# A change to a kernel

A Trainium2 kernel in raw Bass. Each change is traced through the code before it is run; then its result is given, and at the end why.

## The inputs

The reference program's inputs, by name, type and shape:

~~~text
L0_attn_x: float32 [8, 512, 128]
L0_attn_Wq: float32 [128, 128]
L0_attn_Wk: float32 [128, 128]
L0_attn_Wv: float32 [128, 128]
L0_ffn_Wqkv: float32 [6, 128, 3072]
L0_ffn_q_scale: float32 [6, 64]
L0_ffn_k_scale: float32 [6, 64]
L0_ffn_Wo: float32 [6, 1024, 128]
L0_ffn_ln_g: float32 [6, 128]
L0_ffn_ln_b: float32 [6, 128]
L0_ffn_W1: float32 [6, 128, 682]
L0_ffn_b1: float32 [6, 682]
L0_ffn_W2: float32 [6, 341, 128]
L0_ffn_b2: float32 [6, 128]
~~~

## The kernel

This version passes the check below. Parts that the changes do not touch are left out, as marked.

~~~python
from contextlib import ExitStack
import numpy as np
import concourse.bass as bass
from concourse import mybir
F32 = mybir.dt.float32
BF16 = mybir.dt.bfloat16
I32 = mybir.dt.int32
ALU = mybir.AluOpType
ACT = mybir.ActivationFunctionType
AX = mybir.AxisListType
P = 128
B, N, C = 8, 512, 128
T = N // P
EPS = 1e-5
GH, GD = 16, 8
GROUPS = 4
TERMS = ((0, 0), (0, 1), (1, 0), (1, 1), (0, 2), (2, 0))
KROWS = len(TERMS) * GD
FIRST = 6
AROWS = KROWS + 3
RSQRT_MAGIC = float(0x5F3759DF)
class Signal:
    def __init__(self, sem, per):
        self.sem, self.per = sem, per
    def at(self, batch, n):
        assert 1 <= n <= self.per
        return batch * self.per + self.per + n
    def before(self, batch):
        return batch * self.per + self.per
def rsqrt(eng, y, x, t, steps, batch, n):
    eng.tensor_scalar(y.bitcast(I32), x.bitcast(I32), -0.5, RSQRT_MAGIC, ALU.mult, ALU.add).then_inc(steps.sem, 1)
    for i in range(3):
        eng.wait_ge(steps.sem, steps.at(batch, n + 3 * i + 1))
        eng.tensor_tensor(t, y, y, ALU.mult).then_inc(steps.sem, 1)
        eng.wait_ge(steps.sem, steps.at(batch, n + 3 * i + 2))
        eng.scalar_tensor_tensor(t, t, -0.5, x, ALU.mult, ALU.mult).then_inc(steps.sem, 1)
        eng.wait_ge(steps.sem, steps.at(batch, n + 3 * i + 3))
        eng.scalar_tensor_tensor(y, t, 1.5, y, ALU.add, ALU.mult).then_inc(steps.sem, 1)
    eng.wait_ge(steps.sem, steps.at(batch, n + RSQRT_LINKS))
RSQRT_LINKS = 10
NORM_LINKS = RSQRT_LINKS + 2
def layernorm_part(nc, x_dram, ident_dram, X):
    with ExitStack() as ctx:
        sb = lambda n, s, d=F32: ctx.enter_context(nc.sbuf_tensor(n, s, d))
        sem = lambda n: ctx.enter_context(nc.semaphore(n))
        xt = sb("ln_xt", [P, B * T, C])
        xn = sb("ln_xn", [P, B * T, C])
        ident = sb("ln_ident", [P, P])
        stats = sb("ln_stats", [P, B * T, 6])
        mv = sb("ln_mv", [P, B * T, 2])
        var = sb("ln_var", [P, B * T])
        rstd = sb("ln_rstd", [P, B * T])
        tmp = sb("ln_tmp", [P, B * T])
        tr = ctx.enter_context(nc.psum_tensor("ln_tr", [P, 2, 512], F32))
        loaded, ident_loaded, normed, transposed, copied = (
            sem(n) for n in ("ln_loaded", "ln_ident_loaded", "ln_normed", "ln_transposed", "ln_copied"))
        chain = Signal(sem("ln_chain"), 3 + RSQRT_LINKS)
        block = ctx.enter_context(nc.Block())
        @block.sync
        def _(sp):
            sp.dma_start(xt[:], x_dram.rearrange("b (t p) c -> p (b t) c", p=P)).then_inc(loaded, 16)
            sp.dma_start(ident[:], ident_dram).then_inc(ident_loaded, 16)
        @block.vector
        def _(dve):
            dve.sem_inc(chain.sem, chain.per)
            dve.wait_ge(loaded, 16)
            for i in range(B * T):
                last = dve.bn_stats(stats[:, i, :], xt[:, i, :])
            last.then_inc(chain.sem, 1)
            dve.wait_ge(chain.sem, chain.at(0, 1))
            for i in range(B * T):
                last = dve.bn_aggr(mv[:, i, :], stats[:, i, :])
            last.then_inc(chain.sem, 1)
            dve.wait_ge(chain.sem, chain.at(0, 2))
            dve.tensor_scalar(var[:], mv[:, :, 1], EPS, None, ALU.add).then_inc(chain.sem, 1)
            dve.wait_ge(chain.sem, chain.at(0, 3))
            rsqrt(dve, rstd[:], var[:], tmp[:], chain, 0, 3)
            for i in range(B * T):
                dve.tensor_scalar(xn[:, i, :], xt[:, i, :], mv[:, i, 0:1], rstd[:, i:i + 1],
                                  ALU.subtract, ALU.mult).then_inc(normed, 1)
        @block.tensor
        def _(pe):
            pe.wait_ge(ident_loaded, 16)
            for b in range(B):
                pe.wait_ge(normed, T * (b + 1))
                if b >= 2:
                    pe.wait_ge(copied, b - 1)
                for t in range(T):
                    last = pe.transpose(tr[:, b % 2, t * P:(t + 1) * P], xn[:, b * T + t, :], ident[:])
                last.then_inc(transposed, 1)
        @block.scalar
        def _(act):
            for b in range(B):
                act.wait_ge(transposed, b + 1)
                act.copy(X[:, b, 1:1 + N], tr[:, b % 2, :]).then_inc(copied, 1)
# ... lines 96 to 432 stand in the diff
INNER = LH * LD
WIN = 32
NW = N // WIN
SPAN = 2 * WIN
HID = C * 4 * 2 // 3
CHUNKS = tuple((k, min(P, HID - k)) for k in range(0, HID, P))
NC_ = len(CHUNKS)
MASKED = -1e30
TINY = 1e-24
V_G, V_BLN, V_B1, V_B2, NVEC = 0, 1, 2, 2 + 2 * NC_, 3 + 2 * NC_
UNITS = 4
def layers_part(nc, X, d):
    with ExitStack() as ctx:
        sb = lambda n, s, dt=F32: ctx.enter_context(nc.sbuf_tensor(n, s, dt))
        ps = lambda n, s, dt=F32: ctx.enter_context(nc.psum_tensor(n, s, dt))
        sem = lambda n: ctx.enter_context(nc.semaphore("ly_" + n))
        signal = lambda n, per: Signal(sem(n), per)
# ... lines 450 to 458 left out
        ident = sb("ly_ident", [P, P])
        ones = sb("ly_ones", [P, P])
        heads = sb("ly_heads", [P, 32])
# ... lines 462 to 466 left out
        prod = sb("ly_prod", [P, 8, N])
# ... lines 468 to 481 left out
        pt = sb("ly_pt", [P, NW, LH // 2, WIN])
# ... lines 483 to 495 left out
        consts, init = sem("consts"), sem("init")
# ... lines 497 to 503 left out
        proj_ready = signal("proj_ready", 16)
        sq_done = signal("sq_done", 16)
        prod_done = signal("prod_done", 32)
# ... lines 507 to 515 left out
        s_ready = signal("s_ready", 4)
# ... lines 517 to 545 left out
        def layers(eng, body, new_layer=lambda layer: None, old_layer=lambda layer: None):
            last = LAYERS - 1
# ... lines 548 to 599 left out
            def body(core, tail, ffn, fresh):
                if core is None:
                    return
                n, _ = core
                for g in range(UNITS):
                    sp.wait_ge(rot_done.sem, rot_done.at(n, 4 * g + 2))
                    for p in range(2):
                        for half in range(2):
                            sp.dma_start(qp[64 * half:64 * half + 64, g % 2, p], qr[64 * p:64 * p + 64, half]).then_inc(qp_loaded.sem, 16)
                    sp.wait_ge(kn_done.sem, kn_done.at(n, 2 * g + 2))
                    for p in range(2):
                        for z in range(2):
                            for half in range(2):
                                src, dst = 64 * p + 32 * z, 64 * half + 32 * z
                                sp.dma_start(kbd[dst:dst + 32, p, z, WIN:], kn[src:src + 32, half]).then_inc(kbd_loaded.sem, 16)
# ... lines 615 to 627 left out
                def project(g, *tiles):
                    if g == 0:
                        pe.wait_ge(xs_ready.sem, xs_ready.at(n, 2))
                    for i in tiles:
                        k = 4 * g + i - 2
                        if k < 0:
                            pe.wait_ge(prod_done.sem, prod_done.before(n))
                            pe.wait_ge(sq_done.sem, sq_done.before(n))
                        else:
                            pe.wait_ge(prod_done.sem, prod_done.at(n, 2 * k + 2))
                            pe.wait_ge(sq_done.sem, sq_done.at(n, k + 1))
                        pe.matmul(pj_ps[:, i % 2, :], wqk[:, g, i, :], xs[:, WIN:], start=True, stop=True).then_inc(proj_ready.sem, 1)
# ... lines 640 to 838 left out
                def products(g, *tiles):
                    for i in tiles:
                        dve.wait_ge(sq_done.sem, sq_done.at(n, 4 * g + i + 1))
                        for table, k in unit_tables(i):
                            if g == 0:
                                dve.wait_ge(rot_done.sem, rot_done.before(n))
                            elif i % 2 == 0:
                                dve.wait_ge(rot_done.sem, rot_done.at(n, 4 * (g - 1) + i + 2))
                            dve.tensor_tensor(prod[:, k, :], pj_ps[:, i % 2, :], rot[:, table, :], ALU.mult).then_inc(prod_done.sem, 1)
# ... lines 848 to 978 left out
                def exponentials(g, n=n):
                    act.wait_ge(s_less.sem, s_less.at(n, g + 1))
                    act.activation(sx[:, g % 2], sx[:, g % 2], ACT.Exp).then_inc(p_exp.sem, 1)
# ... lines 982 to 1058 left out
        def _(pool):
            for s in (rot_done, s_less, p_ready):
                pool.sem_inc(s.sem, s.per)
            def body(core, tail, ffn, fresh):
# ... lines 1063 to 1065 left out
                def rotate(g, *tiles):
                    for i in tiles:
# ... lines 1068 to 1078 left out
                        else:
# ... lines 1080 to 1083 left out
                            dst = kr[:, i % 2, :]
# ... lines 1085 to 1103 left out
def final_part(nc, sum_dram, ident_dram, X, out_dram):
    with ExitStack() as ctx:
        sb = lambda n, s: ctx.enter_context(nc.sbuf_tensor(n, s, F32))
        sem = lambda n: ctx.enter_context(nc.semaphore(n))
        part = sb("fi_part", [P, B * T, C])
        res = sb("fi_res", [P, B * T, C])
        ident = sb("fi_ident", [P, P])
        xt = sb("fi_xt", [P, 2, N])
        tr = ctx.enter_context(nc.psum_tensor("fi_tr", [P, 2, 512], F32))
        loaded, copied, transposed, added, stored = (sem("fi_" + n) for n in ("loaded", "copied", "transposed", "added", "stored"))
# ... lines 1114 to 1116 left out
        def _(sp):
            sp.dma_start(part[:], rows(sum_dram)).then_inc(loaded, 16)
            sp.dma_start(ident[:], ident_dram).then_inc(loaded, 16)
            for b in range(B):
                sp.wait_ge(added, b + 1)
                sp.dma_start(rows(out_dram)[:, b * T:(b + 1) * T], res[:, b * T:(b + 1) * T]).then_inc(stored, 16)
            sp.wait_ge(stored, 16 * B)
        @block.scalar
        def _(act):
            for b in range(B):
                if b >= 2:
                    act.wait_ge(transposed, b - 1)
                act.copy(xt[:, b % 2, :], X[:, b, 1:1 + N]).then_inc(copied, 1)
        @block.tensor
        def _(pe):
            pe.wait_ge(loaded, 32)
            for b in range(B):
# ... lines 1134 to 1136 left out
                for t in range(T):
                    last = pe.transpose(tr[:, b % 2, t * P:(t + 1) * P], xt[:, b % 2, t * P:(t + 1) * P], ident[:])
                last.then_inc(transposed, 1)
        @block.vector
        def _(dve):
            dve.wait_ge(loaded, 32)
            for b in range(B):
                dve.wait_ge(transposed, b + 1)
                dve.tensor_tensor(res[:, b * T:(b + 1) * T].rearrange("p t c -> p (t c)"), tr[:, b % 2, :],
                                  part[:, b * T:(b + 1) * T].rearrange("p t c -> p (t c)"), ALU.add).then_inc(added, 1)
def program(nc, a):
    with nc.sbuf_tensor("x_all", [P, B, 1 + N], F32) as X:
# ... lines 1149 to 1159 left out
def rotation_tables():
    f = np.float32
    half = np.arange(0, LD, 2, dtype=f)
    t = np.arange(N, dtype=f)
    ang = t[:, None] * (f(1.0) / np.power(f(10000.0), half / f(LD))).astype(f)[None]
    scale = np.power(((half + f(0.4 * LD)) / f(1.4 * LD))[None], ((t - N // 2) / f(WIN // 2))[:, None]).astype(f)
    four = [f(8.0) * np.cos(ang) * scale, f(8.0) * np.sin(ang) * scale, np.cos(ang) / scale, np.sin(ang) / scale]
    return np.ascontiguousarray(np.stack([np.tile(a.T, (4, 1)) for a in four], axis=1).astype(f))
def score_mask():
# ... lines 1169 to 1171 left out
    first = (np.arange(P)[:, None] >= WIN) | (k[None] >= WIN)
# ... lines 1173 to 1176 left out
def constants():
# ... lines 1178 to 1181 left out
    return {
        "ident": np.eye(P, dtype=np.float32),
        "ones": np.full((P, P), 1.0 / C, np.float32),
        "heads": (p[:, None] // 32 == np.arange(32)[None] % 4).astype(np.float32),
        "pick": pick,
        "mask": score_mask(),
        "identb": np.eye(P, dtype=np.float32),
# ... lines 1189 to 1191 left out
def laid_out(i):
    a = {k: np.asarray(v) for k, v in i.items()}
    swap = np.arange(P) ^ 1
    wq, wk, wv = a["L0_attn_Wq"].T, a["L0_attn_Wk"].T, a["L0_attn_Wv"].T
    qkv = a["L0_ffn_Wqkv"].reshape(LAYERS, C, 3, LH, LD)
    qk = qkv[:, :, :2].reshape(LAYERS, C, 2, UNITS, 4, 2, HALF).transpose(0, 1, 3, 2, 5, 4, 6)
    pair = lambda m: m.reshape(LAYERS, LH // 2, P, C).transpose(0, 2, 1, 3)
    w2 = np.zeros((LAYERS, NC_, P, C), np.float32)
    vec = np.zeros((LAYERS, P, NVEC), np.float32)
    for c, (k, w) in enumerate(CHUNKS):
        w2[:, c, :w] = a["L0_ffn_W2"][:, k:k + w]
        for side in range(2):
            vec[:, :w, V_B1 + side * NC_ + c] = a["L0_ffn_b1"][:, side * HID + k:side * HID + k + w]
    gains = np.stack([np.tile(a["L0_ffn_" + name].reshape(LAYERS, 2, HALF)[:, half], (1, 4))
                      for name in ("q_scale", "k_scale") for half in range(2)], axis=2)
    vec[:, :, V_G], vec[:, :, V_BLN], vec[:, :, V_B2] = a["L0_ffn_ln_g"], a["L0_ffn_ln_b"], a["L0_ffn_b2"]
    return {
        "x": a["L0_attn_x"],
        "ga_w": np.stack([wq, wq[:, swap], wk, wk[:, swap], wv], axis=1),
        "wqk": qk.reshape(LAYERS, C, UNITS, 4, P),
        "wv": pair(qkv[:, :, 2].reshape(LAYERS, C, INNER).transpose(0, 2, 1)),
        "wo": pair(a["L0_ffn_Wo"]),
        "w1": a["L0_ffn_W1"],
        "w2": w2.transpose(0, 2, 1, 3),
        "vec": vec,
        "gains": gains,
    }
def kernel(**inputs):
    import ml_dtypes
    import concourse.bacc as bacc
    from concourse.bass_utils import run_bass_kernel_spmd
    nc = bacc.Bacc("TRN2", target_bir_lowering=False, num_devices=1)
    arrays = {**laid_out(inputs), **constants()}
    for n in ("mask", "identb"):
        arrays[n] = arrays[n].astype(ml_dtypes.bfloat16)
# ... lines 1227 to 1233 stand in the diff
    return r.results[0]["out_dram"]
~~~

## The check

Each version is built for the chip and then run in the instruction-level simulator with its race detector on. The run must end, and the outputs must be finite and agree with the reference within bounds. A version can fail by a data race, a semaphore race, a deadlock, NaN or inf, wrong values, a read of memory that it has not written, or a refusal by the build. The simulator fills memory that was never written with NaN and refuses most reads of bytes that still belong to an earlier tile. The race detector takes semaphore waits and drains, with what follows from them, as order. Queue order serves between TensorE's matmuls and transposes, except in the row-tile case below; on another engine it does not order a compute instruction's write after an earlier compute instruction's read, whatever the distance. It also counts as data races, when nothing orders them, two engines on one PSUM bank and 32-partition quadrant, reads included; two matmuls from different row tiles of one tiling mode into one bank and quadrant; and two Pool instructions in which different Q7 cores both read or both write the same 16 partitions, the cores being counted from each operand's start partition. A wait on an engine's compute instruction covers its earlier compute instructions. Most reads of SBUF or PSUM bytes last written under another tensor's name are refused, padding included.

## Change 1, to the kernel above

~~~diff
--- before.py
+++ after.py
@@ -96,337 +96,362 @@
         @block.gpsimd
         def _(pool):
             pool.memset(X[:, :, 0:1], 0.0)
+ONE_PAIR = float(np.array([0x3F803F80], np.uint32).view(np.float32)[0])
+class Tally:
+    def __init__(self, sem, per):
+        self.sem, self.per = sem, per
+    def at(self, batch, n):
+        assert 1 <= n <= self.per and batch >= 0
+        return batch * self.per + n
 def global_attention_part(nc, x_dram, w_dram, rope_dram, ident_dram, X, sum_dram, parts_dram, maxes_dram):
     with ExitStack() as ctx:
         sb = lambda n, s, d=F32: ctx.enter_context(nc.sbuf_tensor(n, s, d))
         ps = lambda n, s, d=F32: ctx.enter_context(nc.psum_tensor(n, s, d))
         sem = lambda n: ctx.enter_context(nc.semaphore(n))
-        signal = lambda n, per: Signal(sem(n), per)
+        tally = lambda n, per: Tally(sem("ga_" + n), per)
+        HP = GH // 2
+        MH = GH * T // 2
+        QUADS = 4 * T
         w = sb("ga_w", [P, 5, P])
         rope = sb("ga_rope", [P, 2, N])
         ident = sb("ga_ident", [P, P])
-        xa = sb("ga_xa", [P, N])
         prod = sb("ga_prod", [P, 4, N])
         full = sb("ga_full", [P, 2, 3, N])
         parts = sb("ga_parts", [P, 2, 3, N], BF16)
-        qs = sb("ga_qs", [P, 2, GH // 2, N], BF16)
-        ks = sb("ga_ks", [P, 2, GH // 2, N], BF16)
-        va = sb("ga_va", [P, 2, T, GH, 32])
-        mx = sb("ga_mx", [P, GH * T])
-        mfull = sb("ga_mfull", [GH * T, 3, P])
-        mparts = sb("ga_mparts", [GH * T, 3, P], BF16)
-        pt = sb("ga_pt", [P, 8, 2, N])
+        qs = sb("ga_qs", [P, 3, HP, N], BF16)
+        ks = sb("ga_ks", [P, 3, HP, N], BF16)
+        va = sb("ga_va", [P, 3, T, GH, 32])
+        mx = sb("ga_mx", [P, 2, HP // 2, 2, T])
+        mfull = sb("ga_mfull", [MH, 2, 3, P])
+        mparts = sb("ga_mparts", [MH, 2, 3, P], BF16)
+        pt = sb("ga_pt", [P, 3, 4, N])
         os = sb("ga_os", [P, 2, N])
         rec = sb("ga_rec", [P, T, 4])
-        xraw = sb("ga_xraw", [P, T, C])
-        y = sb("ga_y", [P, T, C])
-        f_ps = ps("ga_f_ps", [P, 2, N])
-        s_ps = ps("ga_s_ps", [P, 4, N])
+        xraw = sb("ga_xraw", [P, 2, T, C])
+        y = sb("ga_y", [P, 2, T, C])
+        f_ps = ps("ga_f_ps", [P, 2, 2, N])
+        s_ps = ps("ga_s_ps", [P, 3, N])
         pv_ps = ps("ga_pv_ps", [P, N])
-        aux_ps = ps("ga_aux_ps", [P, N])
-        consts, init = sem("ga_consts"), sem("ga_init")
-        xa_ready = signal("ga_xa_ready", 1)
-        proj_ready = signal("ga_proj_ready", 5)
-        prod_done = signal("ga_prod_done", 4)
-        v_ready = signal("ga_v_ready", 1)
-        full_ready = signal("ga_full_ready", 6)
-        parts_ready = signal("ga_parts_ready", 6)
-        parts_out = [signal(f"ga_{n}_parts_out", 16) for n in "qk"]
-        stacked = signal("ga_stacked", 16 * 4 * len(TERMS))
-        s_ready = signal("ga_s_ready", 64)
-        max_done = signal("ga_max_done", 64)
-        mt_ready = signal("ga_mt_ready", 1)
-        m_steps = signal("ga_m_steps", 6)
-        m_out = signal("ga_m_out", 16)
-        m_rows = [signal(f"ga_m_rows_{n}", 32) for n in ("first", "rest")]
-        st_ready = signal("ga_st_ready", 32)
-        exp_done = signal("ga_exp_done", 32)
-        pv_done = signal("ga_pv_done", 16)
-        os_ready = signal("ga_os_ready", 4)
-        ot_ready = signal("ga_ot_ready", 4)
-        out_steps = signal("ga_out_steps", 8)
-        x_loaded = signal("ga_x_loaded", 16)
-        y_ready = signal("ga_y_ready", 1)
-        stored = signal("ga_stored", 16)
+        consts, va_set, ks_set = sem("ga_consts"), sem("ga_va_set"), sem("ga_ks_set")
+        proj_ready = tally("proj_ready", 3)
+        prod_done = tally("prod_done", 4)
+        v_ready = tally("v_ready", 1)
+        full_ready = tally("full_ready", 12)
+        parts_out = [tally(f"{n}_parts_out", 16) for n in "qk"]
+        stacked = tally("stacked", 16 * 4 * len(TERMS))
+        f_ready = tally("f_ready", 32)
+        max_done = tally("max_done", 32)
+        mt_ready = tally("mt_ready", 2)
+        neg_done = tally("neg_done", 2)
+        cut_done = tally("cut_done", 10)
+        m_out = [tally(f"m_out_{h}", 16) for h in range(2)]
+        m_rows = [tally(f"m_rows_{h}", 32) for h in range(2)]
+        s_ready = tally("s_ready", 64)
+        exp_done = tally("exp_done", 64)
+        pv_done = tally("pv_done", QUADS)
+        os_ready = tally("os_ready", 4)
+        ot_ready = tally("ot_ready", 4)
+        out_steps = tally("out_steps", 8)
+        x_loaded = tally("x_loaded", 16)
+        y_ready = tally("y_ready", 1)
+        stored = tally("stored", 16)
         block = ctx.enter_context(nc.Block())
-        def place(h):
-            return 64 * (h % 2), h // 2
-        def batches(eng, body):
-            body(0, 0, None, None)
-            with eng.Fori(0, B // 2 - 1) as i:
-                body(2 * i + 1, 1, 2 * i, 0)
-                body(2 * i + 2, 0, 2 * i + 1, 1)
-            body(B - 1, 1, B - 2, 0)
-            body(None, None, B - 1, 1)
+        known = lambda n: n if 0 <= n < B else None
+        def stages(body):
+            for s in range(B + 3):
+                body(known(s), known(s - 1), known(s - 2), known(s - 3))
         @block.sync
         def _(sp):
-            for s in (*parts_out, stacked, m_out, *m_rows, x_loaded, stored):
-                sp.sem_inc(s.sem, s.per)
             sp.dma_start(w[:], w_dram).then_inc(consts, 16)
             sp.dma_start(rope[:], rope_dram).then_inc(consts, 16)
             sp.dma_start(ident[:], ident_dram).then_inc(consts, 16)
-            sp.wait_ge(init, 3)
-            def body(n, slot, b, old):
+            sp.wait_ge(ks_set, 1)
+            def send_maxima(n, h):
+                sp.wait_ge(cut_done.sem, cut_done.at(n, 5 * h + 5))
+                sp.dma_start(maxes_dram[n, h].rearrange("c r n -> r c n"), mparts[:, h]).then_inc(m_out[h].sem, 16)
+            def take_maxima(n, h):
+                sp.wait_ge(m_out[h].sem, m_out[h].at(n, 16))
+                src = maxes_dram[n, h].rearrange("c (hp z t) n -> z c hp (t n)", z=2, t=T)
+                for z in range(2):
+                    sp.dma_start(qs[64 * z + KROWS:64 * z + AROWS, n % 3, 4 * h:4 * h + 4], src[z]).then_inc(m_rows[h].sem, 16)
+            def body(a, n, b, past):
                 if b is not None:
-                    sp.wait_ge(y_ready.sem, y_ready.before(b))
-                    sp.dma_start(xraw[:], x_dram[bass.ds(b, 1)].rearrange("o (t p) c -> p (o t) c", p=P)).then_inc(x_loaded.sem, 16)
-                if n is not None:
-                    for a in range(2):
-                        sp.wait_ge(parts_ready.sem, parts_ready.at(n, 3 * a + 3))
-                        sp.dma_start(parts_dram[bass.ds(n, 1), :, a].rearrange("o p c n -> (o p) c n"), parts[:, a]).then_inc(parts_out[a].sem, 16)
-                    if b is not None:
-                        sp.wait_ge(st_ready.sem, st_ready.before(b))
-                    for a, dst in ((0, qs), (1, ks)):
-                        sp.wait_ge(parts_out[a].sem, parts_out[a].at(n, 16))
+                    if b >= 2:
+                        sp.wait_ge(y_ready.sem, y_ready.at(b - 2, 1))
+                    sp.dma_start(xraw[:, b % 2], x_dram[b].rearrange("(t p) c -> p t c", p=P)).then_inc(x_loaded.sem, 16)
+                if a is not None:
+                    sp.wait_ge(full_ready.sem, full_ready.at(a, 6))
+                    sp.dma_start(parts_dram[a, :, 0], parts[:, 0]).then_inc(parts_out[0].sem, 16)
+                if b is not None:
+                    send_maxima(b, 1)
+                if a is not None:
+                    sp.wait_ge(full_ready.sem, full_ready.at(a, 12))
+                    sp.dma_start(parts_dram[a, :, 1], parts[:, 1]).then_inc(parts_out[1].sem, 16)
+                if b is not None:
+                    take_maxima(b, 1)
+                if a is not None:
+                    if past is not None:
+                        sp.wait_ge(s_ready.sem, s_ready.at(past, 64))
+                    for i, dst in ((0, qs), (1, ks)):
+                        sp.wait_ge(parts_out[i].sem, parts_out[i].at(a, 16))
                         for z in range(2):
                             for j, term in enumerate(TERMS):
                                 at = 64 * z + GD * j
-                                src = parts_dram[bass.ds(n, 1), :, a, term[a]].rearrange("o (hp z d) n -> z d (o hp) n", z=2, d=GD)
-                                sp.dma_start(dst[at:at + GD, slot], src[z]).then_inc(stacked.sem, 16)
-                    sp.wait_ge(m_steps.sem, m_steps.at(n, 6))
-                    sp.dma_start(maxes_dram[bass.ds(n, 1)].rearrange("o c r n -> (o r) c n"), mparts[:]).then_inc(m_out.sem, 16)
-                    sp.wait_ge(m_out.sem, m_out.at(n, 16))
-                    src = maxes_dram[bass.ds(n, 1)].rearrange("o c (hp z t) n -> z c (o hp) (t n)", z=2, t=T)
-                    for part, heads in enumerate((slice(0, 2), slice(2, GH // 2))):
-                        for z in range(2):
-                            sp.dma_start(qs[64 * z + KROWS:64 * z + AROWS, slot, heads], src[z][:, heads]).then_inc(m_rows[part].sem, 16)
-                if b is not None:
-                    sp.wait_ge(y_ready.sem, y_ready.at(b, 1))
-                    sp.dma_start(sum_dram[bass.ds(b, 1)].rearrange("o (t p) c -> p (o t) c", p=P), y[:]).then_inc(stored.sem, 16)
-            batches(sp, body)
-            sp.wait_ge(stored.sem, stored.before(B))
+                                src = parts_dram[a, :, i, term[i]].rearrange("(hp z d) n -> z d hp n", z=2, d=GD)
+                                sp.dma_start(dst[at:at + GD, a % 3], src[z]).then_inc(stacked.sem, 16)
+                if past is not None:
+                    sp.wait_ge(y_ready.sem, y_ready.at(past, 1))
+                    sp.dma_start(sum_dram[past].rearrange("(t p) c -> p t c", p=P), y[:, past % 2]).then_inc(stored.sem, 16)
+                if n is not None:
+                    send_maxima(n, 0)
+                    take_maxima(n, 0)
+            stages(body)
+            sp.wait_ge(stored.sem, stored.at(B - 1, 16))
         @block.tensor
         def _(pe):
-            for s in (proj_ready, s_ready, mt_ready, st_ready, pv_done, ot_ready):
-                pe.sem_inc(s.sem, s.per)
             pe.wait_ge(consts, 48)
-            def body(n, slot, b, old):
-                def projections():
-                    pe.wait_ge(xa_ready.sem, xa_ready.at(n, 1))
-                    pe.wait_ge(max_done.sem, max_done.before(n))
-                    for i in range(4):
-                        if i >= 2:
-                            pe.wait_ge(prod_done.sem, prod_done.at(n, i - 1))
-                        pe.matmul(f_ps[:, i % 2, :], w[:, i, :], xa[:], start=True, stop=True).then_inc(proj_ready.sem, 1)
+            ring = {"used": 0, "freed": [None, None]}
+            def slot(freed_by, value):
+                k = ring["used"] % 2
+                if ring["freed"][k] is not None:
+                    last, count = ring["freed"][k]
+                    pe.wait_ge(last.sem, count)
+                ring["freed"][k] = (freed_by, value)
+                ring["used"] += 1
+                return k
+            def project(a, side):
+                k = slot(prod_done, prod_done.at(a, 2 * side + 2))
+                for i in range(2):
+                    last = pe.matmul(f_ps[:, k, i, :], w[:, 2 * side + i, :], X[:, a, 1:1 + N], start=True, stop=True)
+                last.then_inc(proj_ready.sem, 1)
+            def values(a):
+                k = slot(v_ready, v_ready.at(a, 1))
+                for t in range(T):
+                    last = pe.matmul(f_ps[:, k, 0, t * P:(t + 1) * P], X[:, a, 1 + t * P:1 + (t + 1) * P], w[:, 4, :], start=True, stop=True)
+                last.then_inc(proj_ready.sem, 1)
+            def first(n, i):
+                hp, t = i // T, i % T
+                if i == 0:
+                    pe.wait_ge(stacked.sem, stacked.at(n, stacked.per))
+                k = slot(max_done, max_done.at(n, i + 1))
+                for z in range(2):
+                    last = pe.matmul(f_ps[:, k, z, :], qs[64 * z:64 * z + KROWS, n % 3, hp, t * P:(t + 1) * P],
+                                     ks[64 * z:64 * z + KROWS, n % 3, hp, :], start=True, stop=True)
+                last.then_inc(f_ready.sem, 1)
+            def transposed_maxima(n, h):
+                pe.wait_ge(max_done.sem, max_done.at(n, 16 * h + 16))
+                k = slot(neg_done, neg_done.at(n, h + 1))
+                pe.matmul(f_ps[0:MH, k, 0, 0:P], mx[:, h].rearrange("p a z t -> p (a z t)"), ident[:], start=True, stop=True).then_inc(mt_ready.sem, 1)
+            def second(b, q, half):
+                j, kt = q // T, q % T
+                if half == 0 and q == 0:
+                    pe.wait_ge(m_rows[0].sem, m_rows[0].at(b, 32))
+                if half == 0 and q == 2 * T:
+                    pe.wait_ge(m_rows[1].sem, m_rows[1].at(b, 32))
+                hp = 2 * j + half
+                at = 64 * b + 4 * q + 2 * half
+                if at >= 2:
+                    pe.wait_ge(exp_done.sem, at - 1)
+                for z in range(2):
+                    pe.matmul(s_ps[:, (at + z) % 3, :], ks[64 * z:64 * z + AROWS, b % 3, hp, kt * P:(kt + 1) * P],
+                              qs[64 * z:64 * z + AROWS, b % 3, hp, :], start=True, stop=True).then_inc(s_ready.sem, 1)
+            def pv(b, q):
+                j, kt = q // T, q % T
+                pe.wait_ge(exp_done.sem, exp_done.at(b, 4 * q + 4))
+                if q == 0:
+                    pe.wait_ge(v_ready.sem, v_ready.at(b, 1))
+                if kt == 0 and j:
+                    pe.wait_ge(os_ready.sem, os_ready.at(b, j))
+                elif kt == 0 and b:
+                    pe.wait_ge(os_ready.sem, os_ready.at(b - 1, 4))
+                for c in range(4):
+                    last = pe.matmul(pv_ps[32 * c:32 * c + 32, :], va[:, b % 3, kt, 4 * j + c, :], pt[:, (QUADS * b + q) % 3, c, :],
+                                     start=(kt == 0), stop=(kt == T - 1), skip_group_check=True)
+                last.then_inc(pv_done.sem, 1)
+            def out(b, j):
+                pe.wait_ge(os_ready.sem, os_ready.at(b, j + 1))
+                k = slot(out_steps, out_steps.at(b, 2 * j + 2))
+                for t in range(T):
+                    last = pe.transpose(f_ps[:, k, 0, t * P:(t + 1) * P], os[:, j % 2, t * P:(t + 1) * P], ident[:])
+                last.then_inc(ot_ready.sem, 1)
+            def body(a, n, b, past):
+                for q in range(QUADS):
                     if b is not None:
-                        pe.wait_ge(m_steps.sem, m_steps.at(b, 1))
-                    for t in range(T):
-                        last = pe.matmul(aux_ps[:, t * P:(t + 1) * P], xa[:, t * P:(t + 1) * P], w[:, 4, :], start=True, stop=True)
-                    last.then_inc(proj_ready.sem, 1)
-                def first(i):
-                    z, hp = place(i // T)
-                    t = i % T
-                    if i == 0:
-                        pe.wait_ge(stacked.sem, stacked.at(n, stacked.per))
-                        pe.wait_ge(prod_done.sem, prod_done.at(n, 4))
-                    if i >= 2:
-                        pe.wait_ge(max_done.sem, max_done.at(n, i - 1))
-                    pe.matmul(f_ps[:, i % 2, :], qs[z:z + KROWS, slot, hp, t * P:(t + 1) * P], ks[z:z + KROWS, slot, hp, :],
-                              start=True, stop=True).then_inc(s_ready.sem, 1)
-                def transposed_maxima():
-                    pe.wait_ge(max_done.sem, max_done.at(n, 64))
-                    if b is None:
-                        pe.wait_ge(v_ready.sem, v_ready.at(n, 1))
-                    else:
-                        pe.wait_ge(out_steps.sem, out_steps.at(b, 8))
-                    pe.matmul(aux_ps[0:GH * T, 0:P], mx[:], ident[:], start=True, stop=True).then_inc(mt_ready.sem, 1)
-                def second(q, c):
-                    z, hp = place(4 * (q // T) + c)
-                    kt, pair = q % T, 2 * q + c // 2
-                    if q == 0 and c == 0:
-                        pe.wait_ge(m_rows[0].sem, m_rows[0].at(b, 32))
-                    if q == T and c == 0:
-                        pe.wait_ge(m_rows[1].sem, m_rows[1].at(b, 32))
-                    if c % 2 == 0:
-                        if pair < 2:
-                            pe.wait_ge(exp_done.sem, exp_done.before(b))
-                        else:
-                            pe.wait_ge(exp_done.sem, exp_done.at(b, pair - 1))
-                    mm = pe.matmul(s_ps[:, 2 * (pair % 2) + c % 2, :], ks[z:z + AROWS, old, hp, kt * P:(kt + 1) * P],
-                                   qs[z:z + AROWS, old, hp, :], start=True, stop=True)
-                    if c % 2 == 1:
-                        mm.then_inc(st_ready.sem, 1)
-                def pv(q, c):
-                    j, kt = q // T, q % T
-                    if c == 0:
-                        pe.wait_ge(exp_done.sem, exp_done.at(b, 2 * q + 2))
-                        if q == 0:
-                            pe.wait_ge(v_ready.sem, v_ready.at(b, 1))
-                            pe.wait_ge(os_ready.sem, os_ready.before(b))
-                        elif kt == 0:
-                            pe.wait_ge(os_ready.sem, os_ready.at(b, j))
-                    mm = pe.matmul(pv_ps[32 * c:32 * c + 32, :], va[:, old, kt, 4 * j + c, :], pt[:, (2 * q + c // 2) % 8, c % 2, :],
-                                   start=(kt == 0), stop=(kt == T - 1), skip_group_check=True)
-                    if c == 3:
-                        mm.then_inc(pv_done.sem, 1)
-                def out(j):
-                    pe.wait_ge(os_ready.sem, os_ready.at(b, j + 1))
-                    if j:
-                        pe.wait_ge(out_steps.sem, out_steps.at(b, 2 * j))
-                    elif n is not None:
-                        pe.wait_ge(v_ready.sem, v_ready.at(n, 1))
-                    else:
-                        pe.wait_ge(m_steps.sem, m_steps.at(b, 1))
-                    for t in range(T):
-                        last = pe.transpose(aux_ps[:, t * P:(t + 1) * P], os[:, j % 2, t * P:(t + 1) * P], ident[:])
-                    last.then_inc(ot_ready.sem, 1)
-                if n is not None:
-                    projections()
-                if b is None:
-                    for i in range(GH * T):
-                        first(i)
-                else:
-                    for q in range(16):
-                        for c in range(4):
-                            i = 2 * 4 * (q - FIRST) + 2 * c
-                            front = n is not None and 0 <= i < GH * T
-                            if front: first(i)
-                            second(q, c)
-                            if front: first(i + 1)
-                            if q >= 1:
-                                pv(q - 1, c)
-                        if q >= 5 and q % 4 == 1:
-                            out(q // 4 - 1)
-                    for c in range(4):
-                        pv(15, c)
-                    out(3)
-                if n is not None:
-                    transposed_maxima()
-            batches(pe, body)
+                        second(b, q, 0)
+                    if q == 0 and a is not None:
+                        project(a, 0)
+                    if q == 1 and a is not None:
+                        values(a)
+                    if n is not None:
+                        first(n, 2 * q)
+                    if q and b is not None:
+                        pv(b, q - 1)
+                    if q == 0 and past is not None:
+                        pv(past, QUADS - 1)
+                    if b is not None:
+                        second(b, q, 1)
+                    if q == 0 and a is not None:
+                        project(a, 1)
+                    if q == 1 and b is not None:
+                        transposed_maxima(b, 1)
+                    if q == 9 and n is not None:
+                        transposed_maxima(n, 0)
+                    if n is not None:
+                        first(n, 2 * q + 1)
+                    if q == 2 and past is not None:
+                        out(past, 3)
+                    if q in (6, 10, 14) and b is not None:
+                        out(b, q // T - 1)
+            stages(body)
         @block.vector
         def _(dve):
-            for s in (prod_done, max_done, m_steps, out_steps):
-                dve.sem_inc(s.sem, s.per)
-            dve.memset(va[:], 0.0).then_inc(init, 1)
-            dve.memset(ks[:], 1.0).then_inc(init, 1)
-            dve.wait_ge(init, 2)
-            dve.memset(va[:, :, :, :, GD:GD + 1], 1.0).then_inc(init, 1)
+            dve.memset(va[:], 0.0).then_inc(va_set, 1)
+            dve.wait_ge(va_set, 1)
+            dve.memset(va[:, :, :, :, GD:GD + 1], 1.0).then_inc(va_set, 1)
             dve.wait_ge(consts, 48)
-            def body(n, slot, b, old):
-                def products():
-                    dve.wait_ge(full_ready.sem, full_ready.before(n))
-                    for i in range(4):
-                        dve.wait_ge(proj_ready.sem, proj_ready.at(n, i + 1))
-                        dve.tensor_tensor(prod[:, i, :], f_ps[:, i % 2, :], rope[:, i % 2, :], ALU.mult).then_inc(prod_done.sem, 1)
-                    dve.wait_ge(mt_ready.sem, mt_ready.before(n))
-                def maxima(step):
-                    for i in range(8 * step, 8 * step + 8):
-                        dve.wait_ge(s_ready.sem, s_ready.at(n, i + 1))
-                        dve.tensor_reduce(mx[:, i:i + 1], f_ps[:, i % 2, :], AX.X, ALU.max).then_inc(max_done.sem, 1)
-                def cut_maxima():
-                    dve.wait_ge(mt_ready.sem, mt_ready.at(n, 1))
-                    dve.wait_ge(m_out.sem, m_out.before(n))
-                    dve.tensor_scalar(mfull[:, 0, :], aux_ps[0:GH * T, 0:P], -1.0, None, ALU.mult).then_inc(m_steps.sem, 1)
-                    for c in range(3):
-                        dve.wait_ge(m_steps.sem, m_steps.at(n, 2 * c + 1))
-                        dve.tensor_copy(mparts[:, c, :], mfull[:, c, :]).then_inc(m_steps.sem, 1)
-                        if c < 2:
-                            dve.wait_ge(m_steps.sem, m_steps.at(n, 2 * c + 2))
-                            dve.tensor_tensor(mfull[:, c + 1, :], mfull[:, c, :], mparts[:, c, :], ALU.subtract).then_inc(m_steps.sem, 1)
-                def output(j):
-                    if j == 0:
-                        dve.wait_ge(y_ready.sem, y_ready.before(b))
-                        dve.wait_ge(stored.sem, stored.before(b))
-                    dve.wait_ge(ot_ready.sem, ot_ready.at(b, j + 1))
-                    o = aux_ps[:].rearrange("p (t c e) -> p t c e", t=T, c=4)
-                    if j:
-                        dve.wait_ge(out_steps.sem, out_steps.at(b, 2 * j))
-                    dve.reciprocal(rec[:], o[:, :, :, GD]).then_inc(out_steps.sem, 1)
-                    dve.wait_ge(out_steps.sem, out_steps.at(b, 2 * j + 1))
-                    dve.tensor_tensor(y[:, :, 32 * j:32 * j + 32].rearrange("p t (c d) -> p t c d", d=GD), o[:, :, :, 0:GD],
-                                      rec[:].unsqueeze(3).to_broadcast([P, T, 4, GD]), ALU.mult).then_inc(out_steps.sem, 1)
-                if n is not None:
-                    products()
-                if b is not None:
-                    output(0)
-                for step in range(8):
+            ring = {"used": 0}
+            def slot():
+                ring["used"] += 1
+                return (ring["used"] - 1) % 2
+            def products(a, side):
+                k = slot()
+                dve.wait_ge(proj_ready.sem, proj_ready.at(a, (1, 2)[side]))
+                if a:
+                    dve.wait_ge(full_ready.sem, full_ready.at(a - 1, 6 * side + 1))
+                for i in range(2):
+                    dve.tensor_tensor(prod[:, 2 * side + i, :], f_ps[:, k, i, :], rope[:, i, :], ALU.mult).then_inc(prod_done.sem, 1)
+            def maximum(n, i):
+                k, hp, t = slot(), i // T, i % T
+                dve.wait_ge(f_ready.sem, f_ready.at(n, i + 1))
+                if i == 0 and n:
+                    dve.wait_ge(mt_ready.sem, mt_ready.at(n - 1, 1))
+                if i == 16 and n:
+                    dve.wait_ge(mt_ready.sem, mt_ready.at(n - 1, 2))
+                dve.tensor_reduce(mx[:, hp // 4, hp % 4, :, t], f_ps[:, k], AX.X, ALU.max).then_inc(max_done.sem, 1)
+            def negate(n, h):
+                k = slot()
+                dve.wait_ge(mt_ready.sem, mt_ready.at(n, h + 1))
+                if n:
+                    dve.wait_ge(cut_done.sem, cut_done.at(n - 1, 5 * h + 5))
+                dve.tensor_scalar(mfull[:, h, 0, :], f_ps[0:MH, k, 0, 0:P], -1.0, None, ALU.mult).then_inc(neg_done.sem, 1)
+            def output(b, j):
+                k = slot()
+                if j == 0 and b >= 2:
+                    dve.wait_ge(stored.sem, stored.at(b - 2, 16))
+                dve.wait_ge(ot_ready.sem, ot_ready.at(b, j + 1))
+                o = f_ps[:, k, 0, :].rearrange("p (t c e) -> p t c e", t=T, c=4)
+                if j:
+                    dve.wait_ge(out_steps.sem, out_steps.at(b, 2 * j))
+                elif b:
+                    dve.wait_ge(out_steps.sem, out_steps.at(b - 1, 8))
+                dve.reciprocal(rec[:], o[:, :, :, GD]).then_inc(out_steps.sem, 1)
+                dve.wait_ge(out_steps.sem, out_steps.at(b, 2 * j + 1))
+                dve.tensor_tensor(y[:, b % 2, :, 32 * j:32 * j + 32].rearrange("p t (c d) -> p t c d", d=GD), o[:, :, :, 0:GD],
+                                  rec[:].unsqueeze(3).to_broadcast([P, T, 4, GD]), ALU.mult).then_inc(out_steps.sem, 1)
+            def body(a, n, b, past):
+                for q in range(QUADS):
+                    if q == 0 and a is not None:
+                        products(a, 0)
+                    if q == 1 and a is not None:
+                        slot()
                     if n is not None:
-                        maxima(step)
-                    if b is not None and FIRST + step == 10:
-                        output(1)
-                if b is not None:
-                    output(2)
-                    output(3)
-                if n is not None:
-                    cut_maxima()
-            batches(dve, body)
+                        maximum(n, 2 * q)
+                    if q == 0 and a is not None:
+                        products(a, 1)
+                    if q == 1 and b is not None:
+                        negate(b, 1)
+                    if q == 9 and n is not None:
+                        negate(n, 0)
+                    if n is not None:
+                        maximum(n, 2 * q + 1)
+                    if q == 2 and past is not None:
+                        output(past, 3)
+                    if q in (6, 10, 14) and b is not None:
+                        output(b, q // T - 1)
+            stages(body)
         @block.scalar
         def _(act):
-            for s in (parts_ready, v_ready, exp_done, os_ready):
-                act.sem_inc(s.sem, s.per)
-            act.wait_ge(init, 3)
-            def body(n, slot, b, old):
-                def cut(a, c):
-                    if n is None:
-                        return
-                    if c == 0:
-                        act.wait_ge(parts_out[a].sem, parts_out[a].before(n))
-                    act.wait_ge(full_ready.sem, full_ready.at(n, 3 * a + c + 1))
-                    act.copy(parts[:, a, c, :], full[:, a, c, :]).then_inc(parts_ready.sem, 1)
-                def copy_v():
-                    if n is None:
-                        return
+            act.wait_ge(va_set, 2)
+            uses = {"ring": 0}
+            def copy_v(a, k):
+                act.wait_ge(proj_ready.sem, proj_ready.at(a, 3))
+                if a >= 3:
+                    act.wait_ge(pv_done.sem, pv_done.at(a - 3, QUADS))
+                act.copy(va[:, a % 3, :, :, 0:GD], f_ps[:, k, 0, :].rearrange("p (t h d) -> p t h d", t=T, h=GH)).then_inc(v_ready.sem, 1)
+            def take(b, j):
+                act.wait_ge(pv_done.sem, pv_done.at(b, 4 * j + 4))
+                if j >= 2:
+                    act.wait_ge(ot_ready.sem, ot_ready.at(b, j - 1))
+                elif b:
+                    act.wait_ge(ot_ready.sem, ot_ready.at(b - 1, j + 3))
+                act.copy(os[:, j % 2, :], pv_ps[:]).then_inc(os_ready.sem, 1)
+            def exponentials(b, q):
+                quad = QUADS * b + q
+                if quad >= 3:
+                    act.wait_ge(pv_done.sem, quad - 2)
+                for c in range(4):
+                    at = 4 * q + c
+                    act.wait_ge(s_ready.sem, s_ready.at(b, at + 1))
+                    act.activation(pt[:, quad % 3, c, :], s_ps[:, (64 * b + at) % 3, :], ACT.Exp, scale=float(GD) ** -0.5).then_inc(exp_done.sem, 1)
+            def body(a, n, b, past):
+                first_slot = uses["ring"]
+                if a is not None:
+                    uses["ring"] += 3
+                if n is not None:
+                    uses["ring"] += 33
+                if b is not None:
+                    uses["ring"] += 4
+                if past is not None:
+                    uses["ring"] += 1
+                for q in range(QUADS):
                     if b is not None:
-                        act.wait_ge(pv_done.sem, pv_done.before(b))
-                    act.wait_ge(proj_ready.sem, proj_ready.at(n, 5))
-                    act.copy(va[:, slot, :, :, 0:GD], aux_ps[:].rearrange("p (t h d) -> p t h d", t=T, h=GH)).then_inc(v_ready.sem, 1)
-                def take(j):
-                    act.wait_ge(pv_done.sem, pv_done.at(b, 4 * j + 4))
-                    if j >= 2:
-                        act.wait_ge(ot_ready.sem, ot_ready.at(b, j - 1))
-                    else:
-                        act.wait_ge(ot_ready.sem, ot_ready.before(b))
-                    act.copy(os[:, j % 2, :], pv_ps[:]).then_inc(os_ready.sem, 1)
-                def exponentials(*pairs):
-                    if b is None:
-                        return
-                    for pair in pairs:
-                        act.wait_ge(st_ready.sem, st_ready.at(b, pair + 1))
-                        if pair >= 8 and pair % 2 == 0:
-                            act.wait_ge(pv_done.sem, pv_done.at(b, pair // 2 - 3))
-                        if pair < 8 and pair % 2 == 0:
-                            act.wait_ge(pv_done.sem, pv_done.before(b))
-                        act.activation(pt[:, pair % 8], s_ps[:, 2 * (pair % 2):2 * (pair % 2) + 2, :], ACT.Exp,
-                                       scale=float(GD) ** -0.5).then_inc(exp_done.sem, 1)
-                        if pair >= 9 and pair % 8 == 1:
-                            take(pair // 8 - 1)
-                cut(0, 0); cut(0, 1); copy_v(); cut(0, 2)
-                exponentials(0, 1)
-                cut(1, 0)
-                exponentials(2)
-                cut(1, 1)
-                exponentials(3)
-                cut(1, 2)
-                exponentials(*range(4, 32))
-                if b is not None:
-                    take(3)
-            batches(act, body)
+                        exponentials(b, q)
+                    if q == 1 and a is not None:
+                        copy_v(a, (first_slot + (2 if n is None else 4)) % 2)
+                    if q == 0 and past is not None:
+                        take(past, 3)
+                    if q in (4, 8, 12) and b is not None:
+                        take(b, q // T - 1)
+            stages(body)
         @block.gpsimd
         def _(pool):
-            for s in (xa_ready, full_ready, y_ready):
-                pool.sem_inc(s.sem, s.per)
-            def body(n, slot, b, old):
-                def take_x(n):
-                    pool.wait_ge(proj_ready.sem, proj_ready.before(n))
-                    pool.tensor_copy(xa[:], X[:, bass.ds(n, 1), 1:1 + N].rearrange("p o n -> p (o n)")).then_inc(xa_ready.sem, 1)
-                if b is None:
-                    take_x(0)
+            pool.memset(ks[:].bitcast(F32), ONE_PAIR).then_inc(ks_set, 1)
+            def cut_sums(a, i):
+                if a:
+                    pool.wait_ge(parts_out[i].sem, parts_out[i].at(a - 1, 16))
+                pool.wait_ge(prod_done.sem, prod_done.at(a, 2 * i + 2))
+                pool.tensor_tensor(full[:, i, 0, :], prod[:, 2 * i, :], prod[:, 2 * i + 1, :], ALU.add).then_inc(full_ready.sem, 1)
+                for c in range(3):
+                    pool.wait_ge(full_ready.sem, full_ready.at(a, 6 * i + 2 * c + 1))
+                    pool.tensor_copy(parts[:, i, c, :], full[:, i, c, :]).then_inc(full_ready.sem, 1)
+                    if c < 2:
+                        pool.wait_ge(full_ready.sem, full_ready.at(a, 6 * i + 2 * c + 2))
+                        pool.tensor_tensor(full[:, i, c + 1, :], full[:, i, c, :], parts[:, i, c, :], ALU.subtract).then_inc(full_ready.sem, 1)
+            def cut_maxima(n, h):
+                pool.wait_ge(neg_done.sem, neg_done.at(n, h + 1))
+                if n:
+                    pool.wait_ge(m_out[h].sem, m_out[h].at(n - 1, 16))
+                for c in range(3):
+                    if c:
+                        pool.wait_ge(cut_done.sem, cut_done.at(n, 5 * h + 2 * c))
+                    pool.tensor_copy(mparts[:, h, c, :], mfull[:, h, c, :]).then_inc(cut_done.sem, 1)
+                    if c < 2:
+                        pool.wait_ge(cut_done.sem, cut_done.at(n, 5 * h + 2 * c + 1))
+                        pool.tensor_tensor(mfull[:, h, c + 1, :], mfull[:, h, c, :], mparts[:, h, c, :], ALU.subtract).then_inc(cut_done.sem, 1)
+            def body(a, n, b, past):
+                if a is not None:
+                    cut_sums(a, 0)
+                if b is not None:
+                    cut_maxima(b, 1)
+                if a is not None:
+                    cut_sums(a, 1)
+                if past is not None:
+                    pool.wait_ge(x_loaded.sem, x_loaded.at(past, 16))
+                    pool.wait_ge(out_steps.sem, out_steps.at(past, 8))
+                    pool.tensor_tensor(y[:, past % 2], y[:, past % 2], xraw[:, past % 2], ALU.add).then_inc(y_ready.sem, 1)
                 if n is not None:
-                    pool.wait_ge(parts_ready.sem, parts_ready.before(n))
-                    for a in range(2):
-                        pool.wait_ge(prod_done.sem, prod_done.at(n, 2 * a + 2))
-                        pool.tensor_tensor(full[:, a, 0, :], prod[:, 2 * a, :], prod[:, 2 * a + 1, :], ALU.add).then_inc(full_ready.sem, 1)
-                        for c in range(2):
-                            pool.wait_ge(full_ready.sem, full_ready.at(n, 3 * a + c + 1))
-                            pool.wait_ge(parts_ready.sem, parts_ready.at(n, 3 * a + c + 1))
-                            pool.tensor_tensor(full[:, a, c + 1, :], full[:, a, c, :], parts[:, a, c, :], ALU.subtract).then_inc(full_ready.sem, 1)
-                if n is not None and not (isinstance(n, int) and n == B - 1):
-                    take_x(n + 1)
-                if b is not None:
-                    pool.wait_ge(x_loaded.sem, x_loaded.at(b, 16))
-                    pool.wait_ge(out_steps.sem, out_steps.at(b, 8))
-                    pool.tensor_tensor(y[:], y[:], xraw[:], ALU.add).then_inc(y_ready.sem, 1)
-            batches(pool, body)
+                    cut_maxima(n, 0)
+            stages(body)
 LAYERS = 6
 LH, LD = 16, 64
 HALF = LD // 2
@@ -1227,7 +1252,7 @@
     arrays = {n: np.ascontiguousarray(v) for n, v in arrays.items()}
     aps = {n: nc.dram_tensor("in_" + n, v.shape, mybir.dt.from_np(v.dtype), kind="ExternalInput").ap() for n, v in arrays.items()}
     for n, shape, dt, kind in (("sum", (B, N, C), F32, "Internal"), ("ga_parts", (B, P, 2, 3, N), BF16, "Internal"),
-                               ("ga_maxes", (B, 3, GH * T, P), BF16, "Internal"), ("out", (B, N, C), F32, "ExternalOutput")):
+                               ("ga_maxes", (B, 2, 3, GH * T // 2, P), BF16, "Internal"), ("out", (B, N, C), F32, "ExternalOutput")):
         aps[n] = nc.dram_tensor(n + "_dram", shape, dt, kind=kind).ap()
     program(nc, aps)
     r = run_bass_kernel_spmd(nc, [{"in_" + n: v for n, v in arrays.items()}], core_ids=[0])
~~~

### Trace

1. Hunks in order.
 - Helpers: `ONE_PAIR`; `Tally`, whose counts start at 0 instead of at a preset `per`.
 - Allocation: three slots of `qs`, `ks`, `va`, `pt`; two of `xraw`, `y`, `mfull`, `mparts`, `mx`; `f_ps` `[P,2,2,N]`, `s_ps` `[P,3,N]`, `pv_ps` one bank; `xa` and `aux_ps` go.
 - Loop: an unrolled four-deep pipeline `a, n, b, past` = s, s-1, s-2, s-3, s = 0..10.
 - SP: loads, parts, maxima, stacking, stores.
 - PE: a two-slot ring on `f_ps`, scores in a ring of three, delayed `pv`.
 - DVE, ACT and Pool: matching bodies; Pool now does all the cutting and the `ks` memset.
 - `ga_maxes` shape becomes `(B, 2, 3, 32, P)`.

2. Space. PSUM banks: 4 + 3 + 1 = 8, which fits. SBUF per partition: three 24576-byte `qs`, `ks`, `va`, another 24576 for `pt`, about 51 KiB of the rest with `X` at 16416, near 162 KiB in all. The limit is about 208 KiB.

3. Do the three copies of the ring agree? PE at q=0 takes project 0, first 0, project 1, first 1; at q=1 values, first 2, transposed_maxima(b,1), first 3; at q=9 one more; outs at q=2, 6, 10, 14. DVE calls `slot()` in the same order, with an empty `slot()` for values. ACT uses `first_slot + (2 if n is None else 4)`, and adds 3 + 33 + 4 + 1 per stage, which equals 3 per `a`, 32+1 per `n`, 1+3 per `b`, 1 per `past`. They agree. Each reuse waits for the count stored in `freed[k]`, so a bank is not written while its reader is live.

4. `s_ps`: for `at` = 64b+4q+2half, z=1 overwrites score at-2, whose exponential makes the count at-1; the code waits `exp_done.sem, at - 1`. At at=2 this is 1, for bank 0; at at=64 it is 63. Consecutive users of a bank come from opposite z, hence other row tiles, but the wait passes through ACT and `s_ready`, so they are ordered. `first` gives its two z different banks. Closed.

5. `pt` and `pv_ps`. ACT waits `pv_done.sem, quad - 2`, so quad-3 has been read. `pv` at kt=0 waits `os_ready` j, or `os_ready.at(b - 1, 4)`. ACT does exponentials(b,0), take(past,3), exponentials(b,1); PE does pv(past,15), second(b,0,1), then pv(b,0) at q=1. No cycle. At q=1 second(b,1,1) precedes transposed_maxima(b,1), which needs `v_ready`; ACT can therefore finish exponentials(b,1) and reach `copy_v`. At s=10 pv(7,15), take(7,3) and out(7,3) still run.

6. Can SP block PE? second(b,8,0) needs `m_rows[1]`; that follows transposed_maxima(b,1) at q=1, Pool's cut, and SP's parts waits, which need nothing of PE later than q=1. `m_rows[0]` comes from the end of the previous stage. No cycle is found.

7. Who writes the operands? The `ks` memset views bf16 as fp32 with bits 0x3F803F80, two bf16 ones; SP waits `ks_set`, and PE follows through `stacked`. `qs` rows 0..47 come by stacking and 48..50 by `take_maxima`; later rows are unread. Stacking slot a%3 waits `s_ready.at(past, 64)`. `va` zeros and ones precede `copy_v` by `va_set` 2; reuse waits `pv_done.at(a - 3, 16)`. The row order of `mx`, (a z t), matches `c (hp z t) n`. The `X` slices are ready at section start as before.

8. Pool chains: `parts` are guarded by `parts_out`, `prod` by `full_ready.at(a - 1, 6 * side + 1)`, and `mfull` by `cut_done.at(n - 1, 5 * h + 5)`. Pool waits between dependent steps, and operands start at partition 0. Closed.

9. Shared DMA semaphores. Is any count reachable while two batches' DMAs are in flight?
 - `stacked`: batch n+1 is stacked only after `full_ready.at(a, 12)`, which needs project(a,1), queued on PE behind the wait in first(n,0). Closed.
 - `m_rows`: separated by transposed maxima that PE issues after its earlier wait. Closed.
 - `parts_out`, `m_out`: SP waits for each in its own stage. Closed.

10. `x_loaded`: SP at stage s=2 issues the load for b=0, at s=3 that for b=1. Only `if b >= 2` adds a wait, and it is for `y_ready.at(b - 2, 1)`. Pool waits `x_loaded.at(past, 16)` at stage 3, past=0, value 16. Load 1 has by then no ordering with that wait: SP issues it at the top of stage 3. Does any SP wait of stage 2 cover load 0's arrival? Those are on `full_ready`, `cut_done`, `parts_out`, `m_out`; none descends from `x_loaded`, which only Pool awaits. So 16 can be met by increments of load 0 or load 1. In general load b waits only for y(b-2), leaving b-1 and b together in flight. The Trainium skill's DMA page says two DMAs in flight on one semaphore can fill each other's count, and that completion is not FIFO per issuing engine. This is not closed.

11. `stored` likewise: DVE output(b,0) at q=6 waits `stored.at(b - 2, 16)`. Store b-1 may be issued once output(past,3) at q=2 and Pool's add are done, with nothing having awaited store b-2. At b=2 the value 16 can come from store 0 or store 1. The removed code kept one batch in flight with `y_ready.before(b)` and `stored.before(b)`.

12. Weighing. Layout, the ring and the compute chains appear sound, and no deadlock or wrong index is found. The missing order in steps 10 and 11 does not depend on the schedule: the waits exist and the competing increments are unordered. The `x_loaded` wait comes first, at past=0. In practice load 0 is a whole stage old and the values would probably be right, so the forecast is that the detector reports a semaphore race; the remaining doubt is whether it regards increments from one DMA queue as ordered.

Verdict before the run: it fails with a semaphore race (chance of passing: 27 in 100).

### Result

The version passed the check. It also gave the right result on a Trainium2 chip.

## Why change 1 passed

A near version failed with a semaphore race:

~~~text
SemaphoreRace: DVE (I-3198) waits for semaphore $107 ga_init >= 1, which can be met by Pool (I-5268) (incremented it to 1) and also by DVE (I-3196) (incremented it to 2): on hardware the wait may pass after either.
~~~

From that version to this one:

~~~diff
--- before.py
+++ after.py
@@ -133,5 +133,5 @@
         s_ps = ps("ga_s_ps", [P, 3, N])
         pv_ps = ps("ga_pv_ps", [P, N])
-        consts, init = sem("ga_consts"), sem("ga_init")
+        consts, va_set, ks_set = sem("ga_consts"), sem("ga_va_set"), sem("ga_ks_set")
         proj_ready = tally("proj_ready", 3)
         prod_done = tally("prod_done", 4)
@@ -166,5 +166,5 @@
             sp.dma_start(rope[:], rope_dram).then_inc(consts, 16)
             sp.dma_start(ident[:], ident_dram).then_inc(consts, 16)
-            sp.wait_ge(init, 3)
+            sp.wait_ge(ks_set, 1)
             def send_maxima(n, h):
                 sp.wait_ge(cut_done.sem, cut_done.at(n, 5 * h + 5))
@@ -306,7 +306,7 @@
         @block.vector
         def _(dve):
-            dve.memset(va[:], 0.0).then_inc(init, 1)
-            dve.wait_ge(init, 1)
-            dve.memset(va[:, :, :, :, GD:GD + 1], 1.0).then_inc(init, 1)
+            dve.memset(va[:], 0.0).then_inc(va_set, 1)
+            dve.wait_ge(va_set, 1)
+            dve.memset(va[:, :, :, :, GD:GD + 1], 1.0).then_inc(va_set, 1)
             dve.wait_ge(consts, 48)
             ring = {"used": 0}
@@ -372,5 +372,5 @@
         @block.scalar
         def _(act):
-            act.wait_ge(init, 3)
+            act.wait_ge(va_set, 2)
             uses = {"ring": 0}
             def copy_v(a, k):
@@ -416,5 +416,5 @@
         @block.gpsimd
         def _(pool):
-            pool.memset(ks[:].bitcast(F32), ONE_PAIR).then_inc(init, 1)
+            pool.memset(ks[:].bitcast(F32), ONE_PAIR).then_inc(ks_set, 1)
             def cut_sums(a, i):
                 if a:
~~~

The two places where the pipeline could most easily lose order are start-up and the DMA counts.

At start-up, DVE must finish zeroing `va` before writing its ones. The near version used one `init` for both DVE memsets and Pool's `ks` memset. Its message says that DVE's wait for `ga_init >= 1` could be met by Pool (I-5268) as well as DVE (I-3196). Here only DVE raises `va_set`, so `dve.wait_ge(va_set, 1)` can mean only the zeroing; SP waits `ks_set`, raised once.

The counts of `x_loaded` hold through the SP queue. Load 0 is issued at s=2, then parts stores whose `parts_out[i].at(a, 16)` SP awaits before load 1 at s=3. Load and store both have 128 partitions outermost, so by the Trainium skill's DMA page each uses 16 engines, and a semaphore increment lands only after that engine's earlier writes. Load 0's increments are therefore in. At s=8, with no `a`, the awaited `m_out` of 32 rows, also 16 engines, does this for load 6 before load 7. Stores likewise: store 5 is covered by `m_out` before store 6. Only stores 6 and 7 may overlap, and only the final wait for all 128 needs them.

The trace in hindsight. Step 10 went wrong with "none descends from `x_loaded`". It took for granted that only a wait on that semaphore can show load 0 done. The printed order in SP's body shows otherwise: the load, then the stores to `parts_dram`, then `sp.wait_ge(parts_out[i].sem, parts_out[i].at(a, 16))`. The step cited the warning that completion is not FIFO per issuing engine, but not the strongly ordered increment on the same page, nor the count of 16 engines on both sides.

Step 11 repeated the error: between stores 0 and 1 lie the awaited parts stores of s=4. Step 12's claim that the missing order is independent of the schedule falls with both.

Step 7 passed over the split of `va_set` from `ks_set` without naming the race it avoids. In step 2 the rest is 51008 bytes, just under 50 KiB; the total near 162 KiB stands.

To carry over. When several DMAs from one queue share a counting semaphore, each adding 16, and the next increment is not ordered after the wait it could meet, look for an awaited later DMA on that queue before the next increment is issued, and check that both it and the earlier one use all 16 SDMA engines. When a memset moves to another engine, check that no intermediate wait on a shared semaphore can be met by its increment.
